# A change to a kernel

A Trainium2 kernel in raw Bass. Each change is traced through the code before it is run; then its result is given, and at the end why.

## The inputs

From the reference program:

~~~python
kernel_name = 'mk_gps_d1_gnn_r8_5c8d10'
~~~

The reference program's inputs, by name, type and shape:

~~~text
x: float32 [1250, 512]
src: int32 [40000]
dst: int32 [40000]
edge_weight1: float32 [40000, 1]
L0_gnn_eps: float32 [4]
L0_gnn_We: float32 [4, 1, 512]
L0_gnn_be: float32 [4, 512]
L0_gnn_W1: float32 [4, 512, 512]
L0_gnn_b1: float32 [4, 512]
L0_gnn_gamma: float32 [4, 512]
L0_gnn_beta: float32 [4, 512]
L0_gnn_W2: float32 [4, 512, 512]
L0_gnn_b2: float32 [4, 512]
L0_mix_Wq: float32 [512, 512]
L0_mix_bq: float32 [512]
L0_mix_Wk: float32 [512, 512]
L0_mix_bk: float32 [512]
L0_mix_Wv: float32 [512, 512]
L0_mix_bv: float32 [512]
L0_mix_Wp: float32 [512, 512]
L0_mix_bp: float32 [512]
L0_ffn_Ws: float32 [512, 8]
L0_ffn_bs: float32 [8]
L0_ffn_W1: float32 [8, 512, 256]
L0_ffn_b1: float32 [8, 256]
L0_ffn_W2: float32 [8, 256, 512]
L0_ffn_b2: float32 [8, 512]
~~~

## The kernel

This version passes the check below. Parts that the changes do not touch are left out, as marked.

~~~python
import concourse.bass as bass
from concourse import mybir
from contextlib import ExitStack
def build_gps_block(nc, io, out):
    f32, i32, b16 = mybir.dt.float32, mybir.dt.int32, mybir.dt.bfloat16
    ALU, ACT, AX = mybir.AluOpType, mybir.ActivationFunctionType, mybir.AxisListType
    P = 128
    N, D = io["x"].shape
    E = io["src"].shape[0]
    L = io["L0_gnn_W1"].shape[0]
    NE, _, F = io["L0_ffn_W1"].shape
    HD = D // 8
# ... lines 13 to 15 left out
    NT = -(-N // P)
# ... lines 17 to 37 left out
    MIXED = (1, 2, 3)
# ... lines 39 to 54 left out
    WIN = 32
    NW = -(-N // WIN)
    AW = N + WIN + 2
# ... lines 58 to 94 left out
    def step_tiles(l, j):
        if j == 0:
            return [(0, 0, chunks_of(l, 0).index(0))]
# ... lines 98 to 103 left out
    def done(l, j):
        return sum_order(l).index(j) + 1
    def l_sums(l, j):
        before = sum(len(parts_of(m, i)) for m in range(l) for i in range(NJ[m] - FINE))
# ... lines 108 to 181 left out
        at = KV0 + 5 * t // 2
# ... lines 183 to 192 left out
    for at, tiles in NORMS:
        pe_jobs[at] += [("norms", t) for t in tiles]
    dve_jobs[45].append(("norms", 0))
    for m, at in enumerate((3, 5, 7)):
# ... lines 197 to 217 left out
    def row_tile(l, t):
        return (t * SR, SR) if l < L - 1 else (t * P, rows(t))
    with ExitStack() as ctx:
        def sb(name, shape, dt=f32):
            return ctx.enter_context(nc.sbuf_tensor(name, shape, dt))
        def sem(name):
            return ctx.enter_context(nc.semaphore(name))
# ... lines 225 to 239 left out
        onehot = sb("onehot", [P, SLOTS, U, WIN])
        mix = sb("mix", [P, NT, D])
        aggT = sb("aggT", [P, KD, AW])
        xT = sb("xT", [P, KD, NT * P])
        rowbuf = xT[:, :, :].rearrange("p k n -> p (k n)").rearrange("p (t d) -> p t d", t=NT)
        aggflat = aggT[:, :, :].rearrange("p k n -> p (k n)")
# ... lines 246 to 251 left out
        pick_oh = [xT[:, 2 * b:2 * b + 2, 1024:1024 + SW // 2 * WIN] for b in range(2)]
# ... lines 253 to 263 left out
        at = NT * P // 2
# ... lines 265 to 270 left out
        at = (min(RING) - 1) * U * D
# ... lines 272 to 277 left out
        at = 2 * HALF
# ... lines 279 to 282 left out
        at = EXT
# ... lines 284 to 365 left out
        iota = sb("iota", [P, WIN])
# ... lines 367 to 376 left out
        eps1 = sb("eps1", [P, L])
# ... lines 378 to 386 left out
        group_sum = lg[:, :, :, :].rearrange("p a t e -> p (a t e)")[:, 0:KD * WIN].rearrange("p (a n) -> p a n", a=KD)
        NORM = KD * 2
        norms = lg[:, :, :, :].rearrange("p a t e -> p (a t e)")[:, KD * WIN:KD * WIN + NT * NORM].rearrange("p (t h) -> p t h", t=NT)
# ... lines 390 to 392 left out
        iota_i = parts[:, 0, P:P + WIN].bitcast(i32)
# ... lines 394 to 472 left out
        pick_relu = sem("pick_relu")
        pick_summed = sem("pick_summed")
        pick_out = sem("pick_out")
        pick_window = sem("pick_window")
        flushed = sem("flushed")
        slow_idx = sem("slow_idx")
        slow_got = sem("slow_got")
        slow_sum = sem("slow_sum")
        slow_relu = sem("slow_relu")
        slow_oh = sem("slow_oh")
        slow_win = sem("slow_win")
        slow_add = sem("slow_add")
        q_done = sem("q_done")
        k_done = sem("k_done")
        v_done = sem("v_done")
        mix_t = sem("mix_t")
        mix_exp = sem("mix_exp")
        q_ready = sem("q_ready")
        k_ready = sem("k_ready")
        v_ready = sem("v_ready")
        kv_done = sem("kv_done")
        kvblk_ready = sem("kvblk_ready")
        nd_done = sem("nd_done")
        att_ready = sem("att_ready")
        att_turned = sem("att_turned")
        att_columns = sem("att_columns")
        proj_done = sem("proj_done")
        mix_done = sem("mix_done")
        h_done = sem("h_done")
        h_stats = sem("h_stats")
        h_copied = sem("h_copied")
        slow_h = sem("slow_h")
        slow_hs = sem("slow_hs")
        slow_hc = sem("slow_hc")
        mm1_done = sem("mm1_done")
        shift_ready = sem("shift_ready")
        z_ready = sem("z_ready")
        mm2_done = sem("mm2_done")
        b2g_loaded = sem("b2g_loaded")
        biased = sem("biased")
# ... lines 513 to 518 stand in the diff
        logits_done = sem("logits_done")
        logits_copied = sem("logits_copied")
        logits_turned = sem("logits_turned")
        l_exp_in = sem("l_exp_in")
        l_exp = sem("l_exp")
        gate_ready = sem("gate_ready")
        consts_made = sem("consts_made")
        ffn_bias_loaded = sem("ffn_bias_loaded")
        rows_stored = sem("rows_stored")
        rank_done = sem("rank_done")
        places_ready = sem("places_ready")
        token_done = sem("token_done")
        token_ready = sem("token_ready")
        xg_got = [sem(f"xg_got{b}") for b in range(AHEAD)]
        xgT_done = sem("xgT_done")
        xgT_ready = sem("xgT_ready")
        hid_done = sem("hid_done")
        hid_sum = sem("hid_sum")
        hid_ready = sem("hid_ready")
        hidT_done = sem("hidT_done")
        hidT_ready = sem("hidT_ready")
        y_done = sem("y_done")
        y_out = sem("y_out")
        chances_ready = sem("chances_ready")
        chances_done = sem("chances_done")
        pads_out = sem("pads_out")
        block = ctx.enter_context(nc.Block())
        def rows_of(l, j):
            return short if j == 0 else slots[:, slot_of(l, j), :, :]
        def stored_by(t):
            return windows_stored[[t in g for g in STORED].index(True)]
        def by_tile(ap):
            return ap.rearrange("p (t n) -> p t n", n=P)
        def going_at(t):
            if t < SPARE:
                return going[t]
            return parts[:, t - SPARE, :] if t < SPARE + 2 else going[t - SPARE - 2]
        def split_before(l):
            return MIXED.index(l) * NT
# ... lines 558 to 564 left out
        turn_bank = (ps[4], ps[5], ps[7], ps[1])
        def take_bank(l, T):
            return ps[4 + T % TAKES]
# ... lines 568 to 577 left out
        def _(sp):
# ... lines 579 to 621 left out
            def edge_terms(l):
                sp.wait_ge(mm1_done, l * KD)
                sp.dma_start(we_bc[:, :], io["L0_gnn_We"].rearrange("l a d -> (l a) d")[bass.ds(l, 1), :].to_broadcast([P, D])).then_inc(we_loaded, 16)
                sp.dma_start(be_bc[:, :], io["L0_gnn_be"][bass.ds(l, 1), :].to_broadcast([P, D])).then_inc(be_loaded, 16)
# ... lines 626 to 630 left out
            def first_weights(l):
                sp.dma_start(w1[:, :, :], io["L0_gnn_W1"].rearrange("l (k p) n -> p (l k) n", p=P)[:, bass.ds(l * KD, KD), :]).then_inc(w1_loaded, 16)
            def store_table(l):
                for t in range(NT):
                    at, r = row_tile(l - 1, t)
                    sp.wait_ge(staged, (l - 1) * NT + t + 1)
# ... lines 637 to 645 left out
            def second_weights(l):
                sp.wait_ge(mm2_done, l * NT)
                sp.dma_start(b2g_bc, io["L0_gnn_b2"][bass.ds(l, 1), :].to_broadcast([P, D])).then_inc(b2g_loaded, 16)
                sp.dma_start(w2[:, :, :], io["L0_gnn_W2"].rearrange("l (k p) n -> p (l k) n", p=P)[:, bass.ds(l * KD, KD), :]).then_inc(w2_loaded, 16)
# ... lines 650 to 679 left out
            for t in range(NT):
                sp.wait_ge(staged, (L - 1) * NT + t + 1)
# ... lines 682 to 686 left out
        def _(gp):
# ... lines 688 to 693 left out
            gp.iota(iota_i[:, :], [[1, WIN]], base=0, channel_multiplier=0).then_inc(iota_made, 1)
# ... lines 695 to 697 left out
            def gather(to, done, idx):
                gp.indirect_dma_start(out=to, out_offset=None, in_=table[:, :],
                                      in_offset=bass.IndirectOffsetOnAxis(ap=idx, axis=0)).then_inc(done, 16)
# ... lines 701 to 749 left out
            for i in range(NS + BEHIND):
                if i < NS:
                    if i >= AHEAD:
                        gp.wait_ge(y_out, i - AHEAD + 1)
                    gp.indirect_dma_start(out=pairs[i % AHEAD], out_offset=None, in_=pair_table.rearrange("n a d -> n (a d)"),
                                          in_offset=bass.IndirectOffsetOnAxis(ap=token_i[:, i:i + 1], axis=0)).then_inc(xg_got[i % AHEAD], 16)
                if i >= BEHIND:
# ... lines 757 to 760 left out
                    gp.indirect_dma_start(out=out, out_offset=bass.IndirectOffsetOnAxis(ap=out_i[:, j:j + 1], axis=0), in_=yrow[j % len(yrow)],
                                          in_offset=None, bounds_check=N - 1, oob_is_err=False).then_inc(out_stored[j % len(yrow)], 16)
        @block.vector
        def _(v):
# ... lines 765 to 807 left out
            step(v.tensor_scalar(edge_rows[:, 0, :], edge_rows[:, 5, :], float(WIN), BIG, ALU.is_lt, ALU.mult))
# ... lines 809 to 822 left out
            v.memset(aggT[:, :, N:AW], 0.0)
            v.memset(xT[:, :, N:], 0.0)
            v.wait_ge(small_loaded, 128)
            step(v.tensor_scalar(eps1[:, :], eps_bc[:, :], 1.0, None, ALU.add))
            v.wait_ge(xnT_ready, NT)
            for k in range(KD):
                v.tensor_scalar(aggT[:, k, 0:N], xT[:, k, 0:N], eps1[:, 0:1], None, ALU.mult)
# ... lines 830 to 844 left out
            v.sem_inc(flushed)
            v.sem_inc(flushed)
            v.sem_inc(flushed)
            v.sem_inc(slow_add)
            v.sem_inc(prep_done)
            def one_hots(l, j):
# ... lines 851 to 858 left out
                if l in MIXED:
                    (c, u, _), w, uu = tiles[0], width_of(l), U // width_of(l)
                    step(v.tensor_tensor(onehot[:, k, :, :].rearrange("p (u c) n -> p u c n", c=w),
                                         iota[:, :].unsqueeze(1).unsqueeze(1).to_broadcast([P, uu, w, WIN]),
                                         relT[:, c:c + w, u:u + uu].rearrange("p c u -> p u c").unsqueeze(3).to_broadcast([P, uu, w, WIN]), ALU.is_equal))
                    return
                for u in sorted({u for _, u, _ in tiles}):
                    xs = [x for x, tile in enumerate(tiles) if tile[1] == u]
                    c, r = tiles[xs[0]][0], len(xs)
                    ins = v.tensor_tensor(onehot[:, k, xs[0]:xs[0] + r, :], iota[:, :].unsqueeze(1).to_broadcast([P, r, WIN]),
                                          relT[:, c:c + r, u].unsqueeze(2).to_broadcast([P, r, WIN]), ALU.is_equal)
# ... lines 870 to 888 left out
            def add_fine(l, j):
                f = fine_of(l, j)
                if f > 0:
                    one_hots(l, j)
                for p in range(PAIRS):
                    v.wait_ge(last_got[f][p], (l + 1) * PAIR * 16)
                    add_tiles(l, j, range(p * PAIR, (p + 1) * PAIR)).then_inc(last_summed, 1)
                    if p == 0:
                        flush_sets(l, j)
                    if p == 1:
                        flush_picked(l, j)
                if f == FINE - 1:
                    early_stats(l, sorted(EARLY_LAST.values()))
                    flush_set(l, NSET[l] - 1)
            def base_of(c):
                return v.value_load(base_i[0:1, c:c + 1], min_val=0, max_val=N - 1)
            def flush_set(l, s):
                bases = [base_of(c) for c in chunks_of(l, s)]
                v.wait_ge(window_done, SB[l] + s + 1)
                for i, c in enumerate(chunks_of(l, s)):
                    v.wait_ge(flushed, l * (NC + 1) + 3 + ORDER[l]["j", c])
                    at = aggT[:, :, bass.ds(bases[i], WIN)]
                    v.tensor_tensor(at, by_tile(ps[2])[:, :, i * WIN:(i + 1) * WIN], at, ALU.add).then_inc(flushed, 1)
            def flush_sets(l, j):
                for s in sets_at(l, j, FLUSH_BEHIND):
                    flush_set(l, s)
            def flush_pick(l, q):
                base = base_of(picked[q])
                v.wait_ge(pick_window, QB[l] + q + 1)
                v.wait_ge(flushed, l * (NC + 1) + 3 + ORDER[l]["q", q])
                at = aggT[:, :, bass.ds(base, WIN)]
                step(v.tensor_reduce(group_sum, pick_fold[:, :].rearrange("p (a g n) -> p a n g", a=KD, g=G), AX.X, ALU.add))
                v.tensor_tensor(at, group_sum, at, ALU.add).then_inc(flushed, 1)
            def flush_picked(l, j):
                if l in MIXED and fold_at(j - 1) is not None:
                    flush_pick(l, fold_at(j - 1))
            def early_stats(l, es):
                for e in es:
                    v.wait_ge(h_done, early_before(l) + e + 1)
                    v.bn_stats(stats[:, e % KD * NH_CUTS + e // KD, :], early_bank(l, e)[:, 0:HCUT[e // KD][1]]).then_inc(h_stats, 1)
            def picked_places(q):
                v.tensor_tensor(pick_oh[q % 2].rearrange("p a (s n) -> p a s n", n=WIN),
                                iota[:, :].unsqueeze(1).unsqueeze(1).to_broadcast([P, 2, SW // 2, WIN]),
                                slot_rel[:, q, :].rearrange("p (a s) -> p a s", a=2).unsqueeze(3).to_broadcast([P, 2, SW // 2, WIN]), ALU.is_equal)
            def picked_ready(l, q):
                if QB[l] + q >= 2:
                    v.wait_ge(pick_summed, (QB[l] + q - 1) * SW)
                if q > 0:
                    picked_places(q)
                b = source_of(q)
                loads = MIXED.index(l) + 1 if q == 0 else MIXED.index(l) * (NQ // 2) + (q + 1) // 2
                v.wait_ge(pick_loaded[b], loads * 32)
                at = pick_src[b][0:SR, :]
                v.tensor_scalar(at, at, node_up[0:SR, :], None, ALU.is_equal).then_inc(pick_ready, 1)
            def messages(l):
                if l in MIXED:
                    v.wait_ge(terms_ready, l + 1)
                else:
                    v.wait_ge(we_loaded, 16)
                if l in MIXED:
# ... lines 949 to 954 stand in the diff
                    add_edges(l, AHEAD_STEPS)
                else:
                    add_edges(l, 0)
                    one_hots(l, 1)
                for j in range(1, NJ[l]):
                    whole = fine_of(l, j) is None
                    if whole:
                        if l not in MIXED or j > AHEAD_STEPS:
                            add_edges(l, j)
                        flush_sets(l, j)
                        flush_picked(l, j)
                        if l in MIXED and ready_at(j) is not None:
                            picked_ready(l, ready_at(j))
                        if l not in MIXED or j >= AHEAD_STEPS:
                            one_hots(l, j + 1)
                    else:
                        add_fine(l, j)
                    beside(l, j)
                    if whole:
                        early_stats(l, early_of(l, j - 1))
            def general(l):
                left = v.value_load(left_i[0:1, 0:1], min_val=0, max_val=1)
                with v.If(left > 0):
                    with v.Fori(0, NC) as c:
                        v.wait_ge(slow_got, (l * NC + c + 1) * U * 16)
                        for u in range(U):
                            ins = v.scalar_tensor_tensor(out=slots[:, 0, u, :], in0=we_bc[:, :], scalar=wT[:, bass.ds(c, 1), u:u + 1].rearrange("p a b -> p (a b)"),
                                                         in1=slots[:, 0, u, :], op0=ALU.mult, op1=ALU.add)
                        ins.then_inc(slow_sum, 1)
                        v.wait_ge(slow_add, (l * NC + c) * (2 * NW + 1) + 1)
                        v.tensor_copy(f_rem[:, :], remT[:, bass.ds(c, 1), :].rearrange("p a u -> p (a u)")).then_inc(slow_add, 1)
                        with v.Fori(0, NW) as w:
                            done = (l * NC + c) * (2 * NW + 1) + w * 2
                            v.wait_ge(slow_add, done + 2)
                            v.tensor_tensor(f_oh, iota[:, :].unsqueeze(1).to_broadcast([P, U, WIN]),
                                            f_rem[:, :].unsqueeze(2).to_broadcast([P, U, WIN]), ALU.is_equal).then_inc(slow_oh, 1)
                            v.wait_ge(slow_oh, (l * NC + c) * NW + w + 1)
                            v.tensor_scalar(f_rem[:, :], f_rem[:, :], float(WIN), None, ALU.subtract).then_inc(slow_add, 1)
                            v.wait_ge(slow_win, (l * NC + c) * NW + w + 1)
                            at = aggT[:, :, bass.ds(w * WIN, WIN)]
                            v.tensor_tensor(at, ps[0][:, 0:KD * WIN].rearrange("p (a b) -> p a b", a=KD), at, ALU.add).then_inc(slow_add, 1)
# ... lines 996 to 998 left out
            def batch_norm(l, base):
# ... lines 1000 to 1006 left out
                bstep(v.tensor_copy(cur[:, :, :], par[:, :, bass.ds(l * KD, KD)]))
# ... lines 1008 to 1031 left out
            def job(l, kind, i):
                if kind == "q":
# ... lines 1034 to 1036 left out
                    v.scalar_tensor_tensor(out=mix[:, tiles[0]:tiles[-1] + 1, f * P:(f + 1) * P], in0=by_tile(ps[3 + i % 3][:, 0:w]),
                                           scalar=bq_one[:, f:f + 1], in1=by_tile(att_exp[i % 2][:, 0:w]), op0=ALU.add, op1=ALU.max).then_inc(q_ready, 1)
# ... lines 1039 to 1093 left out
                if kind == "window" and i == 1:
                    v.tensor_scalar(by_chunk(edge_of[:, 1, QU:EU]), of_sorted(relT), float(WIN), None, ALU.is_lt)
                    v.tensor_scalar(by_chunk(edge_of[:, 1, 0:QU]), of_picked(relT), float(WIN), None, ALU.is_lt)
# ... lines 1097 to 1187 left out
                v.scalar_tensor_tensor(out=at, in0=by_chunk(edge_of[:, 5, 0:QU]), scalar=-BIG, in1=at, op0=ALU.mult, op1=ALU.add)
                for m, table_of in enumerate((idxT, remT, relT, wT)):
                    ins = v.tensor_copy(of_sorted(table_of), in_order[:, :, m, :])
                step(ins)
            def bias_row(l, t):
                r = row_tile(l, t)[1]
                v.wait_ge(mm2_done, l * NT + t + 1)
                at = (t * D + D - 1) // (NT * P)
                v.wait_ge(z_ready, l * NZ + (KD + 1 if t == 0 else 2 * KD + 1 + at))
                v.tensor_tensor(rowbuf[0:r, t, :], row_bank(t)[0:r, :], b2g_bc[0:r, :], ALU.add).then_inc(biased, 1)
            def stage_row(l, t):
                r = row_tile(l - 1, t)[1]
                v.wait_ge(biased, (l - 1) * NT + t + 1)
                if t >= SPARE + 2:
                    g = [t - SPARE - 2 in group for group in STORED].index(True)
                    v.wait_ge(windows_stored[g], (l + 1) * len(STORED[g]) * 16)
                v.scalar_tensor_tensor(out=going_at(t)[0:r, :], in0=rowbuf[0:r, t, :], scalar=0.0, in1=be_bc[0:r, :],
                                       op0=ALU.max, op1=ALU.add).then_inc(staged, 1)
            def leave_rest(l, t):
                r = row_tile(l - 1, t)[1]
                v.wait_ge(high_ready, split_before(l) + t + 1)
                if split_before(l) + t > 0:
                    v.wait_ge(pieces_ready, split_before(l) + t)
                v.tensor_tensor(rest[0:r, :], going_at(t)[0:r, :], pieces[0:r, t, 0, :], ALU.subtract).then_inc(rest_ready, 1)
            def last_piece(l, t):
                r = row_tile(l - 1, t)[1]
                v.wait_ge(mid_ready, split_before(l) + t + 1)
                v.tensor_tensor(pieces[0:r, t, 2, :], rest[0:r, :], pieces[0:r, t, 1, :], ALU.subtract).then_inc(pieces_ready, 1)
            def stage_rows(l):
                v.wait_ge(b2g_loaded, l * 16)
                for t in range(NT):
                    bias_row(l - 1, t)
                    if t == 0:
                        v.wait_ge(be_loaded, l * 16 + 16)
                    stage_row(l, t)
                    if t >= 2:
                        last_piece(l, t - 2)
                    if t >= 1:
# ... lines 1226 to 1244 stand in the diff
            n[0] += batch_norm(0, n[0])
            for l in MIXED:
                stage_rows(l)
                messages(l)
                general(l)
                if l == L - 1:
                    v.wait_ge(parts_done, JB[L])
                    step(v.memset(ws, 0.0))
                n[0] += batch_norm(l, n[0])
            v.wait_ge(b2g_loaded, L * 16)
            for t in range(NT):
                r = rows(t)
                bias_row(L - 1, t)
                v.wait_ge(biased, (L - 1) * NT + t + 1)
                v.scalar_tensor_tensor(out=mix[0:r, t, :], in0=rowbuf[0:r, t, :], scalar=0.0, in1=mix[0:r, t, :],
                                       op0=ALU.max, op1=ALU.add).then_inc(x2_ready, 1)
                v.wait_ge(x2_ready, t + 1)
                step(v.bn_stats(stats[0:r, t, :], mix[0:r, t, :]))
                step(v.bn_aggr(mv[0:r, t, :], stats[0:r, t, :]))
                for b, (t0, t1) in enumerate(NORMED):
                    if t == t1 - 1:
                        root_of_var(t0, t1, L + 2 + b)
                        if t1 < NT:
                            step(v.scalar_tensor_tensor(out=sc[:, 7, t0:t1], in0=mv[:, t0:t1, 0], scalar=-1.0, in1=sc[:, 3, t0:t1], op0=ALU.mult, op1=ALU.mult))
                            v.sem_inc(shift_ready)
            t0, t1 = NORMED[-1]
            v.wait_ge(staged, (L - 1) * NT + t0)
            for t in range(t0, t1):
                r = rows(t)
                v.tensor_scalar(ln_rows[t][0:r, :], mix[0:r, t, :], mv[0:r, t, 0:1], sc[0:r, 3, t:t + 1], ALU.subtract, ALU.mult).then_inc(staged, 1)
            tokens, tiles, first, end = [experts[:, m, :] for m in range(4)]
            lower = compared[:, 0:NE * NE].rearrange("p (e f) -> p e f", e=NE)
            below = compared[:, NE * NE:2 * NE * NE].rearrange("p (e f) -> p e f", e=NE)
            v.wait_ge(router_loaded, 32)
            v.tensor_scalar(rank_of[:, :], count[:, 0:NS], float(P), None, ALU.mult)
            v.tensor_scalar(sc[:, 6, 0:NE], iota[:, 0:NE], -1.0, float(NE), ALU.mult, ALU.add)
            v.memset(lg[:, 3, 0, :], 0.0)
# ... lines 1282 to 1360 left out
            for i in range(1, NS + 3):
                if i <= NS:
# ... lines 1363 to 1367 left out
                    v.tensor_tensor(hid[j % 2], ps[2 + j % 2][:, 0:F], b1_bc[:, bass.ds(expert[j], 1), :].rearrange("p a f -> p (a f)"), ALU.add).then_inc(hid_sum, 1)
# ... lines 1369 to 1374 left out
                if i >= 3:
# ... lines 1376 to 1379 left out
                    step(v.tensor_tensor(yrow[j % len(yrow)], ps[6 + j % 2][:, :], b2_bc[:, bass.ds(expert[j], 1), :].rearrange("p a d -> p (a d)"), ALU.add))
                    v.scalar_tensor_tensor(out=yrow[j % len(yrow)], in0=yrow[j % len(yrow)], scalar=slot_chance[:, j:j + 1], in1=x2g[j % AHEAD], op0=ALU.mult, op1=ALU.add).then_inc(y_out, 1)
        @block.scalar
        def _(a):
# ... lines 1384 to 1388 left out
            for t in range(NT):
                a.activation(xrow[:, t, :], xrow[:, t, :], ACT.Identity, bias=sc[:, 7, t:t + 1], scale=sc[:, 3, t:t + 1]).then_inc(ln_ready, 1)
# ... lines 1391 to 1395 left out
            def relu(l, j):
                for p, part in enumerate(parts_of(l, j)):
                    a.wait_ge(summed, l_sums(l, j) + p + 1)
                    at = rows_of(l, j)[:, part.start:part.stop, :]
                    a.activation(at, at, ACT.Relu).then_inc(relu_done, 1)
            def parts_copy(l, s):
                a.wait_ge(parts_done, JB[l] + done(l, last_step(l, s)))
                if SB[l] + s >= 2:
                    a.wait_ge(window_done, SB[l] + s - 1)
                q, b = slice(0, len(chunks_of(l, s)) * WIN), (SB[l] + s) % 2
                a.activation(parts[q, b, :], ps[b][q, :], ACT.Copy).then_inc(parts_out, 1)
            def relu_fine(l, j):
                f, k = fine_of(l, j), slot_of(l, j)
                for p in range(PAIRS):
                    a.wait_ge(last_summed, (l * FINE + f) * PAIRS + p + 1)
                    q = slice(p * PAIR, (p + 1) * PAIR)
                    a.activation(slots[:, k, q, :], slots[:, k, q, :], ACT.Relu).then_inc(last_relu, 1)
                if f > 0:
                    parts_copy(l, NSET[l] - 1)
                    early_copy(l, sorted(EARLY_LAST.values()))
            def early_copy(l, es):
                for e in es:
                    a.wait_ge(h_stats, early_before(l) + e + 1)
                    lo, w = HCUT[e // KD]
                    a.activation(xT[:, e % KD, lo:lo + w], early_bank(l, e)[:, 0:w], ACT.Copy).then_inc(h_copied, 1)
            def pick_relus(l, tiles):
                for T in tiles:
                    at = QB[l] * SW + T
                    a.wait_ge(taken, at + 1)
                    if at >= NH:
                        a.wait_ge(pick_summed, at - NH + 1)
                    if T == LATE:
                        a.wait_ge(pieces_ready, split_before(l) + NT)
                    a.activation(picks[T % NH], take_bank(l, T)[:, :], ACT.Relu).then_inc(pick_relu, 1)
            def high_piece(l, t):
                r = row_tile(l - 1, t)[1]
                a.wait_ge(staged, (l - 1) * NT + t + 1)
                a.activation(pieces[0:r, t, 0, :], going_at(t)[0:r, :], ACT.Copy).then_inc(high_ready, 1)
            def mid_piece(l, t):
# ... lines 1435 to 1451 stand in the diff
                    a.wait_ge(pick_window, QB[l] + q)
                a.activation(pick_parts, pick_bank[:, :], ACT.Copy).then_inc(pick_out, 1)
            def messages(l):
                if l in MIXED:
                    first_pieces(l)
                    tiles = tiles_of(l, 0)[0]
                    pick_relus(l, tiles[:FIRST_TAKES])
                    g = [SPARE in group for group in STORED].index(True)
                    a.wait_ge(windows_stored[g], (l + 1) * len(STORED[g]) * 16)
                if l in MIXED:
                    relu(l, 1)
                    pick_relus(l, tiles[FIRST_TAKES:])
                    relu(l, 2)
                    relu(l, 0)
                    pick_copy(l, 0)
                else:
                    relu(l, 0)
                for j in range(1, NJ[l]):
                    if fine_of(l, j) is not None:
                        beside(l, j)
                        relu_fine(l, j)
                        continue
                    if l not in MIXED or j >= AHEAD_STEPS:
                        relu(l, j)
                    for s in sets_at(l, j, COPY_BEHIND):
                        parts_copy(l, s)
                    beside(l, j)
                    early_copy(l, early_of(l, j - 1))
                    if l in MIXED:
                        first, later = tiles_of(l, j)
                        pick_relus(l, first)
                        if copy_at(j) is not None:
                            pick_copy(l, copy_at(j))
                        pick_relus(l, later)
            def general(l):
                a.wait_ge(left_known, 1)
                left = a.value_load(left_i[0:1, 0:1], min_val=0, max_val=1)
                with a.If(left > 0):
                    with a.Fori(0, NC) as c:
                        a.activation(idx_slot[:, :], idxT[:, bass.ds(c, 1), :].rearrange("p a u -> p (a u)"), ACT.Copy).then_inc(slow_idx, 1)
                        a.wait_ge(slow_sum, l * NC + c + 1)
                        a.activation(slots[:, 0, :, :], slots[:, 0, :, :], ACT.Relu).then_inc(slow_relu, 1)
# ... lines 1494 to 1498 left out
            def dense(l):
                root(l + 2, sc[:, 0, 0:KD], sc[:, 1, 0:KD])
                a.wait_ge(shift_ready, l + 1)
                for s, (lo, w) in enumerate(ZCUT):
                    for fo in range(KD):
                        h = xT[:, fo, lo:lo + w] if s < len(ZCUT) - 1 else late_bank(fo)[:, 0:w]
                        a.activation(zT[:, fo, lo:lo + w], h, ACT.Relu,
                                     bias=sc[:, 4, fo:fo + 1], scale=sc[:, 3, fo:fo + 1]).then_inc(z_ready, 1)
            def beside(l, j):
                for kind, i in act_jobs[j - 1] if l == 0 else beside_of(l, j):
                    if kind == "columns":
# ... lines 1510 to 1514 left out
                        a.activation(by_tile(mix[:, i, :])[:, :, 0:rows(i)], by_tile(pick_fold[:, :])[:, :, 0:rows(i)], ACT.Copy).then_inc(att_columns, 1)
# ... lines 1516 to 1518 left out
                    if kind == "q":
# ... lines 1520 to 1524 left out
                        a.activation(tmp, ps[3 + i % 3][:, 0:w], ACT.Relu, bias=bq_neg[:, f:f + 1], scale=-1.0).then_inc(mix_t, 1)
                        a.wait_ge(mix_t, i + 1)
                        a.activation(tmp, tmp, ACT.Exp, scale=-1.0).then_inc(mix_exp, 1)
                    if kind == "k":
# ... lines 1529 to 1534 left out
                        a.activation(tmp, ps[3][0:rows(i), :], ACT.Relu, scale=-1.0).then_inc(mix_t, 1)
                        a.wait_ge(mix_t, QS + i + 1)
                        a.activation(tmp, tmp, ACT.Exp, scale=-1.0).then_inc(mix_exp, 1)
# ... lines 1538 to 1541 left out
            for b, (t0, t1) in enumerate(NORMED[:-1]):
                root(L + 2 + b, sc[:, 0, t0:t1], sc[:, 1, t0:t1])
                a.wait_ge(shift_ready, L + 1 + b)
                for t in range(t0, t1):
                    a.activation(ln_rows[t], mix[:, t, :], ACT.Identity, bias=sc[:, 7, t:t + 1], scale=sc[:, 3, t:t + 1]).then_inc(staged, 1)
# ... lines 1547 to 1576 left out
        def _(pe):
# ... lines 1578 to 1602 left out
            def sum_tiles(l, j, xs):
                k, b = slot_of(l, j), (SB[l] + set_of(l, j)) % 2
                for x in xs:
                    c, u, g = step_tiles(l, j)[x]
                    ins = mm(ps[b][g * WIN:(g + 1) * WIN, :], onehot[:, k, x, :], rows_of(l, j)[:, x, :],
                             u == 0, u == U - 1 or c == 0)
                return ins
            def group_sums(l, j, places=()):
# ... lines 1611 to 1619 left out
                for T in places[len(parts_of(l, j)):]:
                    place_rows(l, T)
# ... lines 1622 to 1636 left out
            def fold_set(l, s):
                pe.wait_ge(parts_out, SB[l] + s + 1)
                pe.wait_ge(flushed, l * (NC + 1) + 3 + (ORDER[l]["j", chunks_of(l, s - 1)[-1]] + 1 if s > 0 else 0))
                q = slice(0, len(chunks_of(l, s)) * WIN)
# ... lines 1641 to 1646 left out
            def first_layer(l, s, fo, bank):
                lo, w = HCUT[s]
                for k in range(KD):
                    ins = mm(bank[:, 0:w], w1[:, k, fo * P:(fo + 1) * P], aggT[:, k, lo:lo + w], k == 0, k == KD - 1)
# ... lines 1651 to 1654 left out
            def early_sum(l, e):
                if e == 0:
                    pe.wait_ge(w1_loaded, l * 16 + 16)
                    if is_first(l):
                        pe.wait_ge(k_ready, NT)
                        pe.wait_ge(kvblk_ready, 1)
                    else:
                        pe.wait_ge(att_ready, NT)
                if e % KD == 0:
                    pe.wait_ge(flushed, l * (NC + 1) + 3 + whole_at(l, e // KD))
                if l in MIXED and e < BESIDE_FOLDS:
                    if e > 0:
                        pe.wait_ge(h_copied, early_before(l) + e)
                    picked_added(l, early_at(e))
                elif l in MIXED:
                    pe.wait_ge(pick_relu, QB[l + 1] * SW)
                    pe.wait_ge(pick_out, QB[l + 1])
                elif FIRST_ORDER[e] in FIRST_ORDER[:e]:
                    pe.wait_ge(h_copied, early_before(l) + max(x for x in range(e) if FIRST_ORDER[x] == FIRST_ORDER[e]) + 1)
                elif FIRST_ORDER[e] == 4:
                    pe.wait_ge(rel_ready, 1)
                first_layer(l, e // KD, e % KD, early_bank(l, e)).then_inc(h_done, 1)
            def picked_added(l, j):
                q = max(x for x in range(NQ) if fold_step(x) < j)
                pe.wait_ge(flushed, l * (NC + 1) + 4 + ORDER[l]["q", q])
            def take_rows(l, T):
                q, s = divmod(T, SW)
                at = QB[l] * SW + T
                if s == 0:
                    pe.wait_ge(pick_ready, QB[l] + q + 1)
                if at >= TAKES:
                    pe.wait_ge(pick_relu, at - TAKES + 1)
                if q == 0:
                    pe.wait_ge(pieces_ready, split_before(l) + s + 1)
                for a in range(SPLIT):
                    ins = mm(take_bank(l, T)[:, :], pick_src[source_of(q)][0:SR + SPLIT, s * P:(s + 1) * P], pieces[0:SR + SPLIT, s, a, :],
                             a == 0, a == SPLIT - 1)
                ins.then_inc(taken, 1)
            def place_rows(l, T):
                q, s = divmod(T, SW)
                g, start, stop = (LANE if q < 1 else LATER_LANE)[s]
                pe.wait_ge(pick_relu, QB[l] * SW + T + 1)
                if s == 0 and QB[l] + q > 0:
                    pe.wait_ge(pick_out, QB[l] + q)
                a, m = divmod(s, SW // 2)
                mm(pick_bank[g * WIN:(g + 1) * WIN, :], pick_oh[q % 2][:, a, m * WIN:(m + 1) * WIN], picks[T % NH],
                   start, stop).then_inc(pick_summed, 1)
            def fold_picked(l, q):
                pe.wait_ge(pick_out, QB[l] + q + 1)
                pe.wait_ge(flushed, l * (NC + 1) + 3 + (ORDER[l]["q", q - 1] + 1 if q > 0 else 0))
                done = sum(1 for e in range(BESIDE_FOLDS) if early_at(e) < fold_step(q))
                if done:
                    pe.wait_ge(h_copied, early_before(l) + done)
                done = [i for j in range(1, fold_step(q)) for kind, i in beside_at(l, j) if kind != "columns"]
                if done:
                    pe.wait_ge(att_ready if l == 1 else mix_done, done[-1] + 1)
                for m in range(KD):
                    ins = pe.transpose(pick_fold[:, m * P:(m + 1) * P], pick_parts[:, m * P:(m + 1) * P], ident[:, :])
                ins.then_inc(pick_window, 1)
            def messages(l):
                if l in MIXED:
                    pe.wait_ge(flushed, l * (NC + 1) + 3)
                    pe.wait_ge(weight_row, (MIXED.index(l) + 1) * 16)
                    tiles = tiles_of(l, 0)[0]
                    for at in range(0, FIRST_TAKES, 3):
                        for T in tiles[at:at + 3]:
                            take_rows(l, T)
                        for T in tiles[max(at - 3, 0):at]:
                            place_rows(l, T)
                if l in MIXED:
                    group_sums(l, 1)
                    for T in tiles[FIRST_TAKES:NEXT_TAKES]:
                        take_rows(l, T)
                    for T in tiles[FIRST_TAKES - 3:FIRST_TAKES]:
                        place_rows(l, T)
                    for T in tiles[NEXT_TAKES:]:
                        take_rows(l, T)
                    for T in tiles[FIRST_TAKES:NEXT_TAKES]:
                        place_rows(l, T)
                    group_sums(l, 2)
                    for T in tiles[NEXT_TAKES:]:
                        place_rows(l, T)
                group_sums(l, 0)
                for j in range(1, NJ[l] - 1):
                    if fine_of(l, j) is not None:
# ... lines 1740 to 1744 left out
                    for T in first:
                        take_rows(l, T)
                    if l not in MIXED or j >= AHEAD_STEPS:
                        group_sums(l, j, places)
                    else:
                        for T in places:
                            place_rows(l, T)
                    fold_sets(l, j)
                    if l in MIXED:
                        if fold_at(j) is not None:
                            fold_picked(l, fold_at(j))
                        for T in later:
                            take_rows(l, T)
                    beside(l, j)
                    early_sums(l, j)
            def general(l):
                with pe.Fori(0, NC) as c:
                    pe.wait_ge(slow_relu, l * NC + c + 1)
                    pe.sem_inc(gather_go)
                    with pe.Fori(0, NW) as w:
                        pe.wait_ge(slow_oh, (l * NC + c) * NW + w + 1)
                        for q in range(KD):
                            for u in range(U):
                                ins = mm(ps[0][:, q * WIN:(q + 1) * WIN], slots[:, 0, u, q * P:(q + 1) * P], f_oh[:, u, :], u == 0, u == U - 1)
# ... lines 1769 to 1881 left out
                if kind == "order":
                    for u in range(U):
                        pe.wait_ge(marked, i * U + u + 1)
                        ins = mm(ps[7][:, i * 4 * U:(i + 1) * 4 * U], order_marks[i][:, u, :],
                                 order_values[:, i * U + u, :, :].rearrange("p v k -> p (v k)"), u == 0, u == U - 1)
                    ins.then_inc(list_done, 1)
                if kind == "list":
                    if i > 0:
                        pe.wait_ge(lists_read, i)
                    for u in range(U):
                        pe.wait_ge(marked, (SORTED + i) * U + u + 1)
                        ins = mm(ps[4][0:3 * SW, 0:P], values[:, i * U + u, :, :].rearrange("p v s -> p (v s)"), marks[:, u, :], u == 0, u == U - 1)
                    ins.then_inc(list_done, 1)
                if kind == "turn":
                    pe.wait_ge(lists_ready, 1)
                    for q in range(NQ):
                        ins = pe.transpose(ps[4][:, q * SW:(q + 1) * SW], listed[0:SW, q, :], ident[0:SW, 0:SW])
                    ins.then_inc(rel_turned, 1)
            def dense(l):
                pe.wait_ge(flushed, (l + 1) * (NC + 1) + 2)
                pe.wait_ge(h_copied, early_before(l) + min(EARLY_LAST.values()) + 1)
                for fo in range(KD):
                    first_layer(l, EC, fo, late_bank(fo)).then_inc(mm1_done, 1)
                pe.wait_ge(h_copied, early_before(l) + NE1)
                pe.wait_ge(w2_loaded, l * 16 + 16)
                for t in range(NT):
                    at, r = row_tile(l, t)
                    if t >= 4:
                        pe.wait_ge(biased, l * NT + t - 3)
                    s = 0 if t == 0 else 1 + min((at + r - 1) // 512, 2)
                    assert at + r <= sum(ZCUT[s])
                    for k in range(KD):
                        if t % 4 == 0 or t == 1:
                            pe.wait_ge(z_ready, l * NZ + s * KD + k + 1)
                        ins = mm(row_bank(t)[0:r, :], zT[:, k, at:at + r], w2[:, k, :], k == 0, k == KD - 1)
                    ins.then_inc(mm2_done, 1)
                if l < L - 1:
                    columns_of(l)
# ... lines 1920 to 1926 stand in the diff
                        ins = pe.transpose(turn_bank[t % 4][:, c * P:c * P + r], rowbuf[0:r, t, c * P:(c + 1) * P], ident[0:r, 0:r])
                    ins.then_inc(rowT, 1)
            for l in range(L):
                messages(l)
                last_step_and_general(l)
                dense(l)
            pe.wait_ge(router_loaded, 32)
            def norm_columns(t):
                r = rows(t)
                pe.wait_ge(staged, (L - 1) * NT + t + 1)
                if t >= 4:
                    pe.wait_ge(lnT_out, t - 3)
                for c in range(KD):
                    ins = pe.transpose(norm_bank(t)[:, c * P:c * P + r], ln_rows[t][0:r, c * P:(c + 1) * P], ident[0:r, 0:r])
                ins.then_inc(lnT, 1)
            def expert_logits(s):
                lo, w = CUT[s]
                pe.wait_ge(biased, L * NT)
                pe.wait_ge(lnT_out, TILES_OF_CUT[s][-1] + 1)
                for k in range(KD):
                    ins = mm(expert_bank[s][k * WIN:(k + 1) * WIN, 0:w], ws[:, k, :], zT[:, k, lo:lo + w], True, True)
                ins.then_inc(logits_done, 1)
            def row_logits(s):
                pe.wait_ge(logits_copied, s + 1)
                if s > 0:
                    pe.wait_ge(lnT_out, 6 + s)
                for i, t in enumerate(TILES_OF_CUT[s]):
                    ins = pe.transpose(logit_bank[s][0:rows(t), i * P:(i + 1) * P], logitT[s][:, i * P:i * P + rows(t)], ident[:, :])
                ins.then_inc(logits_turned, 1)
            for t in range(6):
                norm_columns(t)
            expert_logits(0)
            norm_columns(6)
            norm_columns(7)
            row_logits(0)
            norm_columns(8)
            expert_logits(1)
            norm_columns(9)
# ... lines 1965 to 1983 left out
            for i in range(NS + 3):
# ... lines 1985 to 1992 left out
                if 1 <= i <= NS:
# ... lines 1994 to 1998 left out
                    for k in range(KD):
                        ins = mm(o, xgT[j % 2][:, k * P:(k + 1) * P], ew1[:, bass.ds(expert[j], 1), k, :].rearrange("p a f -> p (a f)"), k == 0, k == KD - 1)
# ... lines 2001 to 2009 left out
                if i >= 3:
# ... lines 2011 to 2014 left out
                    for f in range(KF):
                        ins = mm(ps[6 + j % 2][:, :], hidT[j % 2][:, f * P:(f + 1) * P], ew2[:, bass.ds(expert[j], 1), f, :].rearrange("p a d -> p (a d)"), f == 0, f == KF - 1)
# ... lines 2017 to 2033 left out
~~~

## The check

Each version is built for the chip and then run in the instruction-level simulator with its race detector on. The run must end, and the outputs must be finite and agree with the reference within bounds. A version can fail by a data race, a semaphore race, a deadlock, NaN or inf, wrong values, a read of memory that it has not written, or a refusal by the build. The simulator fills memory that was never written with NaN and refuses most reads of bytes that still belong to an earlier tile.

## Change 1, to the kernel above

~~~diff
--- before.py
+++ after.py
@@ -513,6 +513,7 @@
         agg_init = sem("agg_init")
         rowT = sem("rowT")
         staged = sem("staged")
+        row_cut = sem("row_cut")
         x2_ready = sem("x2_ready")
         lnT = sem("lnT")
         lnT_out = sem("lnT_out")
@@ -949,6 +950,9 @@
                     for j in range(1, AHEAD_STEPS):
                         one_hots(l, j)
                         add_edges(l, j)
+                        if j == 1:
+                            v.wait_ge(rowT, l * NT)
+                            picked_places(0)
                     picked_ready(l, 1)
                     add_edges(l, 0)
                     one_hots(l, AHEAD_STEPS)
@@ -1226,19 +1230,9 @@
                         leave_rest(l, t - 1)
                     if t == 4:
                         picked_ready(l, 0)
-                for t in range(NT):
-                    at, r = row_tile(l - 1, t)
-                    v.wait_ge(rowT, (l - 1) * NT + t + 1)
-                    if t == NT - 1:
-                        picked_places(0)
-                    v.tensor_scalar(aggT[:, :, at:at + r], by_tile(turn_bank[t % 4][:, :])[:, :, 0:r], 0.0, eps1[:, bass.ds(l, 1)],
-                                    ALU.max, ALU.mult).then_inc(agg_init if t < NT - 1 else flushed, 1)
-                    if t == 1:
-                        last_piece(l, NT - 2)
-                    if t == 2:
-                        leave_rest(l, NT - 1)
-                    if t == 4:
-                        last_piece(l, NT - 1)
+                last_piece(l, NT - 2)
+                leave_rest(l, NT - 1)
+                last_piece(l, NT - 1)
             messages(0)
             general(0)
             left_edges()
@@ -1435,17 +1429,31 @@
                 r = row_tile(l - 1, t)[1]
                 a.wait_ge(rest_ready, split_before(l) + t + 1)
                 a.activation(pieces[0:r, t, 1, :], rest[0:r, :], ACT.Copy).then_inc(mid_ready, 1)
+            def cut_row(l, t):
+                r = row_tile(l - 1, t)[1]
+                a.wait_ge(staged, (l - 1) * NT + t + 1)
+                a.activation(rowbuf[0:r, t, :], rowbuf[0:r, t, :], ACT.Relu).then_inc(row_cut, 1)
+            def begin_sums(l, t):
+                at, r = row_tile(l - 1, t)
+                a.wait_ge(rowT, (l - 1) * NT + t + 1)
+                a.activation(aggT[:, :, at:at + r], by_tile(turn_bank[t % 4][:, :])[:, :, 0:r], ACT.Identity,
+                             scale=eps1[:, l:l + 1]).then_inc(agg_init if t < NT - 1 else flushed, 1)
             def terms_copy(l):
                 a.wait_ge(we_loaded, l * 16 + 16)
                 a.activation(terms_bank(l)[:, :], we_bc[:, :], ACT.Copy).then_inc(terms_ready, 1)
             def first_pieces(l):
                 high_piece(l, 0)
+                cut_row(l, 0)
                 for t in range(1, NT):
                     high_piece(l, t)
+                    cut_row(l, t)
                     mid_piece(l, t - 1)
                     if t == 1:
                         terms_copy(l)
-                mid_piece(l, NT - 1)
+                for t in range(NT):
+                    begin_sums(l, t)
+                    if t == 2:
+                        mid_piece(l, NT - 1)
             def pick_copy(l, q):
                 a.wait_ge(pick_summed, (QB[l] + q + 1) * SW)
                 if QB[l] + q >= 1:
@@ -1920,7 +1928,7 @@
             def columns_of(l):
                 for t in range(NT):
                     r = row_tile(l, t)[1]
-                    pe.wait_ge(biased, l * NT + max(t + 1, 8))
+                    pe.wait_ge(row_cut, l * NT + max(t + 1, 8))
                     if t >= 4:
                         pe.wait_ge(agg_init, l * (NT - 1) + t - 3)
                     for c in range(KD):
~~~

### Trace

1. The hunks in order.
   - Semaphores: a new `row_cut` is declared.
   - Vector `messages`: after `add_edges(l, 1)` it gains `v.wait_ge(rowT, l * NT)` and `picked_places(0)`, which writes `pick_oh[0]` inside `xT`.
   - Vector `stage_rows`: the loop that waited on `rowT`, wrote `aggT` from `turn_bank`, and incremented `agg_init` or `flushed` is gone, and `picked_places(0)` with it. The three trailing piece calls stay.
   - Scalar: `cut_row` (Relu in place on `rowbuf`, increments `row_cut`) and `begin_sums` (PSUM to `aggT`, scale `eps1`, increments `agg_init` or `flushed`) are new. `first_pieces` calls both, and `mid_piece(l, NT - 1)` now follows `begin_sums(l, 2)`.
   - Tensor `columns_of`: it waits on `row_cut` instead of `biased`.

2. Count of `row_cut`. For l = 1 the scalar engine increments it once per row tile, so row t leaves it at t+1. `columns_of(0)` waits for `0 * NT + max(t + 1, 8)`: 8 for the first tiles, then t+1, and NT at the end. For l = 3 the scalar engine adds 2·NT+1 to 3·NT, and `columns_of(2)` waits within the same range. The counts match.

3. Does the in-place Relu collide with another reader of `rowbuf`? `stage_row` reads `rowbuf[0:r, t, :]` on the vector engine and increments `staged`. `cut_row` waits for `staged` at `(l - 1) * NT + t + 1`, the completion of that read. The tensor engine reads only after `row_cut`. `bias_row` wrote the row before `stage_row`, which waited on `biased`. The chain biased, staged, row_cut also replaces the removed `biased` wait for PSUM reuse.

4. Is `begin_sums` legal and numerically the same? ScalarE may read PSUM and write SBUF, and the Trainium skill's ScalarE page gives `func(scale * in + bias)` with a per-partition scale operand. The old value was max(x, 0) times `eps1`. The new one is Relu on the row, the transpose, then Identity times `eps1`, and the Relu commutes with a transpose. `eps1` is complete from layer 0's `step`, long before. The result is the same.

5. Can the moved `mid_piece(l, NT - 1)` lock? The scalar engine reaches it after `rowT` 1 to 3 of the layer. Those transposes need `row_cut` 8, and the cuts need only `staged`. The vector engine's `stage_row` calls depend on `biased`; its `last_piece(l, t-2)` needs `mid_ready` t-1, which the scalar loop supplies by `mid_piece(l, t - 1)` at trip t. The final `last_piece(l, NT - 2)` needs mid NT-2, done at trip NT-1. `leave_rest(l, NT - 1)` needs high NT-1, also done, and pieces NT-1. Then mid NT-1 has its `rest_ready`. From t = 4 the tensor engine waits on `agg_init` t-3, given by `begin_sums` of t-4. No cycle is seen.

6. Does `flushed` now have a semaphore race? The scalar increment for layer l occurs after `rowT` reached l·NT, and those transposes follow `dense(l - 1)` on the tensor queue, which waited for all earlier flushes. Vector flushes in layer l wait for at least `l * (NC + 1) + 3`, which needs the scalar increment. The order holds both ways.

7. The new `picked_places(0)`: is the destination free? `pick_oh[0]` is `xT[:, 0:2, 1024:...]`, bytes shared with `rowbuf`. The wait `rowT >= l * NT` equals the old last-trip wait `(l - 1) * NT + NT`, so every transpose has read its row. The overwrite side is safe.

8. Who tells the tensor engine that `pick_oh[0]` is written? The reader is `place_rows`: `mm(pick_bank[...], pick_oh[q % 2][...], picks[T % NH], ...)`. Its waits are `pick_relu` and, at s == 0, `pick_out`. Both are scalar increments. Before the change, `picked_places(0)` preceded on the vector queue the NT-1 `tensor_scalar` that incremented `flushed`, and tensor `messages` opens with `pe.wait_ge(flushed, l * (NC + 1) + 3)`. That carried the one-hot write. Now the same count comes from scalar `begin_sums(l, NT - 1)`, which waits only for `rowT`.

9. Could another edge carry it? For q = 0, `take_rows` waits for `pick_ready` at `QB[l] + 1`, incremented by `picked_ready(l, 0)` at t == 4 of `stage_rows`. That call skips the places because of `if q > 0`, and it precedes them. `take_rows` also waits for `pieces_ready`; its last value comes from `last_piece(l, NT - 1)`, before vector `messages`. `weight_row` is a DMA count and is not waited on behind the new write by any printed line. The scalar `pick_relus` waits `taken`, `pick_summed`, and at `LATE` `pieces_ready`. None follows the new `picked_places(0)`.

10. First trips on the tensor queue for l = 1. At `at = 0` it takes tiles 0 to 2; at `at = 3` it takes 3 to 5 and places 0 to 2, reading `pick_oh[0]`. Meanwhile the vector queue must pass `terms_ready`, `one_hots(l, 1)` and `add_edges(l, 1)`, which adds to gathered rows, before writing those bytes. `FIRST_TAKES` itself is in left-out lines. If it were only 3, tiles 0 to 2 would be placed after `group_sums(l, 1)`. That call's edge sums come from `add_edges(l, 1)`, which still precedes `picked_places(0)` on the vector queue, so the sums alone give no order either. The waits inside `group_sums` are partly left out; with more than three first takes the read comes before it entirely.

11. Would it be never-written memory instead? `xT` has been written by `rowbuf` and earlier data, so the stale bytes are finite. The operand is an SBUF write by the vector engine against a tensor read with nothing between them, which the race detector reports before any comparison of values.

12. Remaining places: the vector flushes into `aggT` wait on `flushed`, so the moved initial sums are ordered. The tensor engine's reuse of banks 4, 5, 7 and 1 in `take_rows` comes after `flushed`, hence after the scalar reads.

13. Weighing: counts, legality and liveness close. The one open fault is the lost edge from `picked_places(0)` to `place_rows`, exposed in layer 1 on the first placed tiles. The forecast is a data race on `pick_oh[0]`, with wrong values only as its consequence.

Verdict before the run: it fails with a data race (chance of passing: 5 in 100).

### Result

The version failed with a data race.

~~~text
RaceCondition: Single-core race (core 0)
READ(xT) without proper synchronization with prior op WRITE(xT) which is DVE instruction #896, but this READ is only synchronized with DVE instructions through #887.
Prior Instruction I-6422 : DVE TensorTensor wait:S[rowT]>=10 out=[dt.float32@xT_set+1024:[[5120, 128], [1280, 2], [1, 160]]] in=[dt.float32@iota_set:[[32, 128], [0, 2], [0, 5], [1, 32]], dt.float32@slot_rel_set:[[130, 128], [1, 10], [0, 32]]] op=AluOpType.is_equal 
Current Instruction I-16715 :  PE Matmult wait:S[pick_relu]>=1 out=[dt.float32@ps3_set:[[512, 32], [1, 512]]] in=[dt.float32@zT_set+1792:[[5000, 128], [1, 512]], dt.float32@xT_set+1024:[[5120, 128], [1, 32]]] start_tensor_calc=True stop_tensor_calc=False tile_size=(128, 32) tile_position=(0, 0)  update:S[pick_summed]++1
~~~

## Trying a fix

Step 8 found it: DVE #896, waiting rowT>=10 (l = 1, NT = 10), is `picked_places(0)` writing xT+1024. The PE matmul behind pick_relu>=1 is `place_rows` for T = 0, covered only through #887. The write needs its own completion count, awaited there.

~~~diff
--- before.py
+++ after.py
@@ -515,4 +515,5 @@
         staged = sem("staged")
         row_cut = sem("row_cut")
+        spots_made = sem("spots_made")
         x2_ready = sem("x2_ready")
         lnT = sem("lnT")
@@ -929,5 +930,5 @@
                     v.bn_stats(stats[:, e % KD * NH_CUTS + e // KD, :], early_bank(l, e)[:, 0:HCUT[e // KD][1]]).then_inc(h_stats, 1)
             def picked_places(q):
-                v.tensor_tensor(pick_oh[q % 2].rearrange("p a (s n) -> p a s n", n=WIN),
+                return v.tensor_tensor(pick_oh[q % 2].rearrange("p a (s n) -> p a s n", n=WIN),
                                 iota[:, :].unsqueeze(1).unsqueeze(1).to_broadcast([P, 2, SW // 2, WIN]),
                                 slot_rel[:, q, :].rearrange("p (a s) -> p a s", a=2).unsqueeze(3).to_broadcast([P, 2, SW // 2, WIN]), ALU.is_equal)
@@ -953,5 +954,5 @@
                         if j == 1:
                             v.wait_ge(rowT, l * NT)
-                            picked_places(0)
+                            picked_places(0).then_inc(spots_made, 1)
                     picked_ready(l, 1)
                     add_edges(l, 0)
@@ -1703,4 +1704,6 @@
                 g, start, stop = (LANE if q < 1 else LATER_LANE)[s]
                 pe.wait_ge(pick_relu, QB[l] * SW + T + 1)
+                if T == 0:
+                    pe.wait_ge(spots_made, MIXED.index(l) + 1)
                 if s == 0 and QB[l] + q > 0:
                     pe.wait_ge(pick_out, QB[l] + q)
~~~

The increment rides on the write itself, once per mixed layer, and tile 0 waits for its layer's count before the first read. The next increment follows a later `rowT` count, hence this wait. New risks are one more semaphore and a cycle if `add_edges(l, 1)` needed a placement; its left-out waits likely concern gathers only. Another edge formerly carried by the vector increments could still be missing, but none is seen in the printed lines. Chance of passing: 84 in 100.

The patched version passed the check.

The pass confirms that the awaited completion count closes the race, and that the new wait locks nothing and adds no semaphore race in the simulator; the patched version was not run on a chip. It cures the fault. The try says that the write needs its own completion count; that is one way, and an awaited increment later on the vector queue, such as the old `flushed` one, could carry the write too. Tile 0's placement, and PE's work queued behind it, may no longer overlap `add_edges(l, 1)`; all else in the change stays. The forecast guessed at that helper's left-out waits, and the pass shows no cycle there.

## Why change 1 failed

A write on one engine is ordered before a read on another only through a completion that the reader awaits, directly or through a chain of other waits. The Trainium skill's overview says that engines run in parallel and synchronize only through semaphores, so a chip could read old `rowbuf` bytes as one-hots.

Before the change, the vector `tensor_scalar` for tile NT - 1 stood behind the one-hot write and incremented `flushed`, which PE awaited on opening `messages`. In the patch the other placements with q = 0 need no wait of their own, since they follow tile 0's on PE's in-order matmul stream. For q > 0, `picked_ready` writes the one-hots before it increments `pick_ready`, which `take_rows` awaits.

The trace in hindsight. Steps 8 and 9 decided it: the `flushed` increment moved to the scalar engine, and no printed wait ahead of tile 0's placement depends on the new write.

Step 12 is false in "reuse of banks 4, 5, 7 and 1 in `take_rows`": `take_bank` returns `ps[4 + T % TAKES]`, which cannot be bank 1; that set is `turn_bank`. Step 5 is off by one in "by `mid_piece(l, t - 1)` at trip t": `last_piece(l, t - 2)` waits for a count of t - 1, which `mid_piece(l, t - 2)` supplies at trip t - 1. Its conclusion that nothing locks stands.

Step 10 leaned on the left-out `FIRST_TAKES` and on unseen waits in `group_sums`; the failing run shows that none of them ordered the read. The pass of the patched version supports, within the simulator only, the closings on counts, liveness and numerics in steps 2 to 6. The trace named no second fault, and none showed.

To carry over. When a semaphore increment moves to another engine, list every earlier write and read on the old engine's queue that the increment also published. For each later access on another engine that conflicts with one of them, find a wait, direct or through a chain, that still follows it.
